# A change to a kernel

A Trainium2 kernel in raw Bass. Each change is traced through the code before it is run; then its result is given, and at the end why.

## The inputs

The reference program's inputs, by name, type and shape:

~~~text
x: float32 [12500, 128]
src: int32 [212500]
dst: int32 [212500]
edge_attr_50: float32 [212500, 50]
edge_weight: float32 [212500]
L0_gnn_mlp_w1: float32 [50, 128]
L0_gnn_mlp_b1: float32 [128]
L0_gnn_mlp_w2: float32 [128, 128]
L0_gnn_mlp_b2: float32 [128]
L0_gnn_lin1_w: float32 [128, 128]
L0_gnn_lin2_w: float32 [128, 128]
L0_gnn_lin2_b: float32 [128]
L0_gnn_lin_w: float32 [128, 128]
L0_gnn_lin_b: float32 [128]
~~~

## The kernel

This version passes the check below.

~~~python
import numpy as np
import concourse.bass as bass
from concourse import mybir
from contextlib import ExitStack
NODES = 12500
EDGES = 212500
D = 128
NG = 50
TILE = 128
NT = -(-EDGES // TILE)
QT = 4
QE = QT * TILE
NQ = -(-NT // QT)
WIN = 64
WIDE = 512
NWIDE = -(-NODES // WIDE)
CHQ = 4
NCH = -(-NQ // CHQ)
LN2 = float(np.log(2.0))
CLAMP = 40.0
EPS = 1e-5
MAGIC = 12582912.0
NNT = -(-NODES // TILE)
NNC = -(-NODES // 512)
def quad(q):
    t0 = q * QT
    n = min(QT, NT - t0)
    last = min(TILE, EDGES - (t0 + n - 1) * TILE)
    return t0, n, last
def gnn_kernel(nc, x, x_t, src_t, dst_t, dbase, ew_t, attr_t, w1, b1, w2, b2, lin1, lin2, lin2b, lin, linb, cen, win, out):
    f32, bf16, i32 = mybir.dt.float32, mybir.dt.bfloat16, mybir.dt.int32
    ALU = mybir.AluOpType
    ACT = mybir.ActivationFunctionType
    XG_N, TB_N, X1_N, OH_N = 6, 4, 3, 3
    AT_N = 3
    xp = nc.dram_tensor("xp_scratch", (NODES, D), f32, kind="Internal").ap()
    ctx = ExitStack()
    with ctx:
        def sb(name, shape, dt=f32):
            return ctx.enter_context(nc.sbuf_tensor(name, shape, dt))
        def ps(name):
            return ctx.enter_context(nc.psum_tensor(name, [128, 512], f32))
        def sem(name):
            return ctx.enter_context(nc.semaphore(name))
        AG = sb("AG", [128, NWIDE * WIDE])
        X = sb("X", [128, NNT * D])
        IX = sb("IX", [128, NT], i32)
        DI = sb("DI", [128, NT], i32)
        REL = sb("REL", [128, NT])
        CC = sb("CC", [128, NT])
        CK = sb("CK", [128, NT])
        BI = sb("BI", [128, NQ], i32)
        BF = sb("BF", [128, NQ])
        W1 = sb("W1", [NG, D])
        W2 = sb("W2", [D, D])
        L1 = sb("L1", [D, D])
        L2 = sb("L2", [D, D])
        L3 = sb("L3", [D, D])
        CEN = sb("CEN", [D, D])
        WI = sb("WI", [128, WIDE])
        B1 = sb("B1", [128, 2])
        B3 = sb("B3", [128, 2])
        ones = sb("ones", [128, 128], bf16)
        VB = sb("VB", [128, NT], bf16)
        FT = sb("FT", [1, NT], i32)
        FL = sb("FL", [1, 1], i32)
        IX1 = sb("IX1", [128, 1], i32)
        D1 = sb("D1", [128, 2])
        C1 = sb("C1", [128, 1])
        BP = [sb(f"BP{i}", [128, 512], bf16) for i in range(2)]
        BR = [sb(f"BR{i}", [128, 2, D]) for i in range(2)]
        AT = [sb(f"AT{i}", [NG, CHQ * QE]) for i in range(AT_N)]
        TB = [sb(f"TB{i}", [128, 512]) for i in range(TB_N)]
        XG = [sb(f"XG{i}", [128, 512]) for i in range(XG_N)]
        OH = [sb(f"OH{i}", [128, QT, WIN]) for i in range(OH_N)]
        HALF = sb("HALF", [128, 1])
        ST = sb("ST", [128, NNT, 6])
        MV = sb("MV", [128, NNT, 2])
        RV = sb("RV", [128, NNT])
        RS = sb("RS", [128, NNT])
        RT = sb("RT", [128, NNT])
        PX = [ps(f"PX{i}") for i in range(X1_N)]
        PW = [ps(f"PW{i}") for i in range(2)]
        PA = [ps(f"PA{i}") for i in range(2)]
        s_wt = sem("s_wt")
        s_tb = sem("s_tb")
        s_dx = sem("s_dx")
        s_xt = [sem(f"s_xt{i}") for i in range(7)]
        s_xn = [sem(f"s_xn{i}") for i in range(7)]
        s_v = sem("s_v")
        s_bp = sem("s_bp")
        s_cw = sem("s_cw")
        s_cst = sem("s_cst")
        s_sin = sem("s_sin")
        s_mv = sem("s_mv")
        s_rl = sem("s_rl")
        s_rs = sem("s_rs")
        s_ce = sem("s_ce")
        s_re = sem("s_re")
        s_pp = sem("s_pp")
        s_xe = sem("s_xe")
        s_xs = [sem(f"s_xs{i}") for i in range(4)]
        s_ag = sem("s_ag")
        s_at = [sem(f"s_at{i}") for i in range(AT_N)]
        s_x1 = sem("s_x1")
        s_cl = sem("s_cl")
        s_ex = sem("s_ex")
        s_ln = sem("s_ln")
        s_h = sem("s_h")
        s_w = sem("s_w")
        s_oh = sem("s_oh")
        s_g = [[sem(f"s_g{i}_{k}") for k in range(QT)] for i in range(XG_N)]
        s_m = sem("s_m")
        s_sc = sem("s_sc")
        s_ac = sem("s_ac")
        s_f1 = sem("s_f1")
        s_fc = sem("s_fc")
        s_fx = sem("s_fx")
        s_fl = sem("s_fl")
        s_fh = sem("s_fh")
        s_f2 = sem("s_f2")
        s_fo = sem("s_fo")
        s_vb = sem("s_vb")
        s_fp = sem("s_fp")
        s_ft = sem("s_ft")
        s_za = sem("s_za")
        s_zg = sem("s_zg")
        s_out = [sem(f"s_out{i}") for i in range(4)]
        def nodes(c):
            n0 = c * 512
            w = min(512, NODES - n0)
            return n0, w, [(o, min(TILE, w - o)) for o in range(0, w, TILE)]
        XC = 4
        NXC = -(-NNC // XC)
        def xchunk(j):
            n0 = j * XC * 512
            return n0, min(XC * 512, NODES - n0)
        BATCH = 5
        NBAT = -(-NNC // BATCH)
        first = ExitStack()
        block = first.enter_context(nc.Block())
        @block.sync
        def _(e):
            e.dma_start(CEN[:, :], cen).then_inc(s_wt, 16)
            e.dma_start(L1[:, :], lin1).then_inc(s_wt, 16)
            e.dma_start(CC[:, :], ew_t).then_inc(s_tb, 16)
            e.dma_start(B1[:, 0:1], b1.rearrange("(p a) -> p a", a=1)).then_inc(s_wt, 16)
            e.dma_start(B3[:, 0:1], lin2b.rearrange("(p a) -> p a", a=1)).then_inc(s_wt, 16)
            for i, b in enumerate((b2, linb)):
                e.dma_start(BR[i][:, 0, :], b.partition_broadcast(128)).then_inc(s_wt, 16)
            for j in range(NXC):
                n0, w = xchunk(j)
                e.dma_start(AG[:, n0:n0 + w], x_t[:, n0:n0 + w]).then_inc(s_xt[j], 16)
                full = w // TILE
                e.dma_start(X[:, n0:n0 + full * TILE].rearrange("p (t d) -> p t d", d=D),
                            x[n0:n0 + full * TILE, :].rearrange("(t p) d -> p t d", p=TILE)).then_inc(s_xn[j], 16)
                if w % TILE:
                    m = w % TILE
                    n1 = n0 + full * TILE
                    e.dma_start(X[0:m, n1:n1 + D], x[n1:n1 + m, :]).then_inc(s_xn[j], 16)
            e.dma_start(IX[:, :], src_t).then_inc(s_dx, 16)
            e.dma_start(DI[:, :], dst_t).then_inc(s_dx, 16)
            e.dma_start(BI[:, :], dbase.partition_broadcast(128)).then_inc(s_dx, 16)
            e.dma_start(W1[:, :], w1).then_inc(s_dx, 16)
            e.dma_start(W2[:, :], w2).then_inc(s_dx, 16)
            e.dma_start(WI[:, :], win).then_inc(s_dx, 16)
            e.dma_start(L2[:, :], lin2).then_inc(s_dx, 16)
            e.dma_start(L3[:, :], lin).then_inc(s_dx, 16)
            def load(k):
                e0 = k * CHQ * QE
                w = min(CHQ * QE, EDGES - e0)
                if k >= AT_N:
                    e.wait_ge(s_x1, min(NQ, (k - AT_N + 1) * CHQ))
                e.dma_start(AT[k % AT_N][:, 0:w], attr_t[:, e0:e0 + w]).then_inc(s_at[k % AT_N], 16)
            for k in range(AT_N):
                load(k)
            for c in range(NNC):
                n0, w, tiles = nodes(c)
                e.wait_ge(s_xe, c + 1)
                full = w // TILE
                slot = XG[c % 4]
                e.dma_start(xp[n0:n0 + full * TILE, :].rearrange("(t p) d -> p t d", p=TILE),
                            slot[:, 0:full * D].rearrange("p (t d) -> p t d", d=D)).then_inc(s_xs[c % 4], 16)
                if w % TILE:
                    n1 = n0 + full * TILE
                    e.dma_start(xp[n1:n1 + w % TILE, :],
                                slot[0:w % TILE, full * D:full * D + D]).then_inc(s_xs[c % 4], 16)
            for k in range(AT_N, NCH):
                load(k)
        @block.gpsimd
        def _(e):
            for c in range(NNC):
                n0, w, _ = nodes(c)
                e.wait_ge(s_ce, c + 1)
                e.memset(AG[:, n0:n0 + WIDE], 0.0).then_inc(s_ag, 1)
            e.wait_ge(s_dx, 128)
            for i in range(4):
                n = len(range(i, NNC, 4))
                e.wait_ge(s_xs[i], 16 * n + (16 if (NNC - 1) % 4 == i and NODES % TILE else 0))
            for q in range(NQ):
                t0, n, last = quad(q)
                if q >= XG_N:
                    e.wait_ge(s_sc, q - XG_N + 1)
                for k in range(n):
                    p = last if k == n - 1 else TILE
                    e.indirect_dma_start(XG[q % XG_N][0:p, k * D:(k + 1) * D], None, xp,
                                         bass.IndirectOffsetOnAxis(ap=IX[0:p, t0 + k:t0 + k + 1], axis=0)
                                         ).then_inc(s_g[q % XG_N][k], 16)
        @block.scalar
        def _(e):
            e.wait_ge(s_cst, 1)
            e.wait_ge(s_cw, 1)
            e.activation(CK[:, :], CK[:, :], ACT.Sin, scale=float(np.pi)).then_inc(s_sin, 1)
            def rstd(b):
                t0, t1 = b * BATCH * 4, min(NNT, (b + 1) * BATCH * 4)
                e.wait_ge(s_mv, b + 1)
                e.activation(RV[:, t0:t1], RV[:, t0:t1], ACT.Ln).then_inc(s_rl, 1)
                e.wait_ge(s_rl, b + 1)
                e.activation(RS[:, t0:t1], RV[:, t0:t1], ACT.Exp, scale=-0.5).then_inc(s_rs, 1)
            e.preload_act_table_set("natural_log_exp_and_others")
            for c in range(NNC):
                n0, w, _ = nodes(c)
                e.wait_ge(s_ce, c + 1)
                if c >= 4:
                    e.wait_ge(s_pp, c - 3)
                e.activation(TB[c % 4][:, 0:w], PX[c % 3][:, 0:w], ACT.Relu).then_inc(s_re, 1)
                if c == 0:
                    rstd(0)
                elif c % BATCH == 2 and c // BATCH + 1 < NBAT:
                    rstd(c // BATCH + 1)
            for q in range(NQ):
                t0, n, last = quad(q)
                w = (n - 1) * TILE + last
                T = TB[q % TB_N]
                e.wait_ge(s_cl, q + 1)
                e.activation(T[:, 0:w], T[:, 0:w], ACT.Exp).then_inc(s_ex, 1)
                e.wait_ge(s_ex, q + 1)
                e.activation(T[:, 0:w], T[:, 0:w], ACT.Ln, scale=0.5, bias=HALF[:, :]).then_inc(s_ln, 1)
        @block.vector
        def _(e):
            chain = [0]
            def link(ins):
                chain[0] += 1
                ins.then_inc(s_v, 1)
                e.wait_ge(s_v, chain[0])
            e.memset(HALF[:, :], 0.5).then_inc(s_cst, 1)
            e.memset(ones[:, :], 1.0).then_inc(s_cst, 1)
            for i in range(2):
                link(e.memset(BP[i][:, :], 0.0))
            e.wait_ge(s_tb, 16)
            link(e.tensor_scalar(CK[:, :], CC[:, :], 0.05, MAGIC, ALU.mult, ALU.add))
            link(e.tensor_scalar_add(CK[:, :], CK[:, :], -MAGIC))
            e.scalar_tensor_tensor(out=CK[:, :], in0=CC[:, :], scalar=0.05, in1=CK[:, :],
                                   op0=ALU.mult, op1=ALU.subtract).then_inc(s_cw, 1)
            e.wait_ge(s_wt, 96)
            for i in range(2):
                for k in range(3):
                    r = BR[i][32 * k:32 * k + 1, :, :]
                    dst = BP[i][32 * k:32 * k + 1, 0:D]
                    link(e.tensor_copy(dst, r[:, 0, :]))
                    for _ in range(k):
                        link(e.tensor_tensor(r[:, 1, :], r[:, 0, :], dst, ALU.subtract))
                        link(e.tensor_copy(r[:, 0, :], r[:, 1, :]))
                        link(e.tensor_copy(dst, r[:, 0, :]))
                    link(e.tensor_copy(BP[i][32 * k:32 * k + 1, D:2 * D], dst))
                    link(e.tensor_copy(BP[i][32 * k:32 * k + 1, 2 * D:4 * D], BP[i][32 * k:32 * k + 1, 0:2 * D]))
            e.tensor_scalar_add(B1[:, 1:2], B1[:, 0:1], -LN2)
            e.tensor_scalar_add(B3[:, 1:2], B3[:, 0:1], -LN2).then_inc(s_bp, 1)
            e.wait_ge(s_bp, 1)
            def stats(b):
                t0, t1 = b * BATCH * 4, min(NNT, (b + 1) * BATCH * 4)
                for t in range(t0, t1):
                    m = min(TILE, NODES - t * TILE)
                    j = t // (4 * XC)
                    if t % (4 * XC) == 0:
                        n0, w = xchunk(j)
                        e.wait_ge(s_xn[j], 32 if w % TILE else 16)
                    if t == t0 and b == NBAT - 1:
                        link(e.memset(ST[:, t1 - 1, :], 1.0))
                    ins = e.bn_stats(ST[0:m, t, :], X[0:m, t * D:(t + 1) * D])
                link(ins)
                for t in range(t0, t1):
                    ins = e.bn_aggr(MV[:, t, :], ST[:, t, :])
                link(ins)
                link(e.tensor_scalar_add(RT[:, t0:t1], MV[:, t0:t1, 1], EPS))
                e.tensor_copy(RV[:, t0:t1], RT[:, t0:t1]).then_inc(s_mv, 1)
            def newton(b):
                t0, t1 = b * BATCH * 4, min(NNT, (b + 1) * BATCH * 4)
                e.wait_ge(s_rs, b + 1)
                link(e.tensor_tensor(RV[:, t0:t1], RS[:, t0:t1], RS[:, t0:t1], ALU.mult))
                link(e.tensor_tensor(RV[:, t0:t1], RV[:, t0:t1], RT[:, t0:t1], ALU.mult))
                link(e.tensor_scalar(RV[:, t0:t1], RV[:, t0:t1], -0.5, 1.5, ALU.mult, ALU.add))
                link(e.tensor_tensor(RS[:, t0:t1], RS[:, t0:t1], RV[:, t0:t1], ALU.mult))
            stats(0)
            for c in range(NNC):
                n0, w, tiles = nodes(c)
                b = c // BATCH
                if c % BATCH == 0:
                    if b + 1 < NBAT:
                        stats(b + 1)
                    newton(b)
                e.wait_ge(s_pp, c + 1)
                if c >= 4:
                    e.wait_ge(s_xs[c % 4], 16 * (c // 4))
                full = w // TILE
                t0 = c * 4
                slot = XG[c % 4]
                ins = e.tensor_tensor(slot[:, 0:full * D].rearrange("p (t d) -> p t d", d=D),
                                      PW[c % 2][:, 0:full * D].rearrange("p (t d) -> p t d", d=D),
                                      RS[:, t0:t0 + full].unsqueeze(2).to_broadcast([128, full, D]), ALU.mult)
                if w % TILE:
                    m = w % TILE
                    ins = e.tensor_scalar(slot[0:m, full * D:full * D + D], PW[c % 2][0:m, full * D:full * D + D],
                                          RS[0:m, t0 + full:t0 + full + 1], None, ALU.mult)
                ins.then_inc(s_xe, 1)
            e.wait_ge(s_sin, 1)
            link(e.tensor_tensor(CK[:, :], CK[:, :], CK[:, :], ALU.mult))
            link(e.tensor_scalar(CC[:, :], CK[:, :], -1.0, 1.0, ALU.mult, ALU.add))
            e.wait_ge(s_dx, 128)
            e.tensor_copy(BF[:, :], BI[:, :])
            link(e.tensor_copy(REL[:, :], DI[:, :]))
            nf = NT // QT
            rel = REL[:, 0:nf * QT].rearrange("p (q t) -> p q t", t=QT)
            link(e.tensor_tensor(rel, rel, BF[:, 0:nf].unsqueeze(2).to_broadcast([128, nf, QT]), ALU.subtract))
            if NT % QT:
                link(e.tensor_scalar(REL[:, nf * QT:NT], REL[:, nf * QT:NT], BF[:, nf:nf + 1], None, ALU.subtract))
            tail = EDGES - (NT - 1) * TILE
            link(e.memset(CK[:, NT - 1:NT], 0.0))
            for p, a, b in ((TILE, 0, NT - 1), (tail, NT - 1, NT)):
                link(e.tensor_scalar(CK[0:p, a:b], REL[0:p, a:b], WIN - 0.5, None, ALU.is_gt))
                link(e.scalar_tensor_tensor(out=CK[0:p, a:b], in0=REL[0:p, a:b], scalar=-0.5, in1=CK[0:p, a:b],
                                            op0=ALU.is_lt, op1=ALU.add))
            link(e.tensor_copy(VB[:, :], CK[:, :]))
            e.tensor_tensor(CK[:, :], CK[:, :], CC[:, :], ALU.mult).then_inc(s_vb, 1)
            for j, a in enumerate(range(0, NT, 512)):
                b = min(NT, a + 512)
                e.wait_ge(s_fp, j + 1)
                e.tensor_copy(FT[:, a:b], PA[j % 2][0:1, 0:b - a]).then_inc(s_ft, 1)
            e.wait_ge(s_ft, j + 1)
            link(e.tensor_reduce(FL[:, :], FT[:, :], mybir.AxisListType.X, ALU.max))
            e.wait_ge(s_ag, NNC)
            for i in range(NQ + 5):
                q = i - 1
                if 0 <= q < NQ:
                    t0, n, last = quad(q)
                    w = (n - 1) * TILE + last
                    e.wait_ge(s_ln, q + 1)
                    T = TB[q % TB_N]
                    e.scalar_tensor_tensor(out=T[:, 0:w], in0=PX[q % X1_N][:, 0:w], scalar=B1[:, 1:2],
                                           in1=T[:, 0:w], op0=ALU.add, op1=ALU.max).then_inc(s_h, 1)
                q = i
                if q < NQ:
                    t0, n, last = quad(q)
                    w = (n - 1) * TILE + last
                    e.wait_ge(s_x1, q + 1)
                    if q >= TB_N:
                        e.wait_ge(s_w, q - TB_N + 1)
                    e.tensor_scalar(TB[q % TB_N][:, 0:w], PX[q % X1_N][:, 0:w], B1[:, 0:1], CLAMP,
                                    ALU.add, ALU.min).then_inc(s_cl, 1)
                q = i - 3
                if 0 <= q < NQ:
                    t0, n, last = quad(q)
                    if q >= OH_N:
                        e.wait_ge(s_sc, q - OH_N + 1)
                    for k in range(n):
                        p = last if k == n - 1 else TILE
                        ins = e.tensor_scalar(OH[q % OH_N][0:p, k, :], WI[0:p, 0:WIN], REL[0:p, t0 + k:t0 + k + 1],
                                              CC[0:p, t0 + k:t0 + k + 1], ALU.is_equal, ALU.mult)
                    ins.then_inc(s_oh, 1)
                    e.wait_ge(s_w, q + 1)
                    for k in range(n):
                        e.wait_ge(s_g[q % XG_N][k], 16 * (q // XG_N + 1))
                    p = last if n == 1 else TILE
                    assert n == 1 or last == TILE
                    G = XG[q % XG_N][0:p, 0:n * D]
                    e.tensor_tensor(G, PW[q % 2][0:p, 0:n * D], G, ALU.mult).then_inc(s_m, 1)
                q = i - 5
                if 0 <= q < NQ:
                    e.wait_ge(s_sc, q + 1)
                    if q:
                        e.wait_ge(s_ac, q)
                    base = e.value_load(BI[0:1, q:q + 1], min_val=0, max_val=NODES - 1)
                    A = AG[:, bass.ds(base, WIN)]
                    e.tensor_tensor(A, A, PA[q % 2][:, 0:WIN], ALU.add).then_inc(s_ac, 1)
            e.wait_ge(s_ac, NQ)
        @block.tensor
        def _(e):
            def center(c):
                n0, w, _ = nodes(c)
                if c % XC == 0:
                    e.wait_ge(s_xt[c // XC], 16)
                if c >= 3:
                    e.wait_ge(s_re, c - 2)
                e.matmul(PX[c % 3][:, 0:w], CEN[:, :], AG[:, n0:n0 + w], start=True, stop=True).then_inc(s_ce, 1)
            e.wait_ge(s_wt, 96)
            center(0)
            for c in range(NNC):
                if c + 1 < NNC:
                    center(c + 1)
                n0, w, tiles = nodes(c)
                e.wait_ge(s_re, c + 1)
                if c >= 2:
                    e.wait_ge(s_xe, c - 1)
                for k, (o, m) in enumerate(tiles):
                    ins = e.matmul(PW[c % 2][0:m, k * D:(k + 1) * D], TB[c % 4][:, o:o + m], L1[:, :],
                                   start=True, stop=True)
                ins.then_inc(s_pp, 1)
            e.wait_ge(s_dx, 128)
            e.wait_ge(s_bp, 1)
            e.wait_ge(s_cst, 2)
            e.wait_ge(s_vb, 1)
            for j, a in enumerate(range(0, NT, 512)):
                b = min(NT, a + 512)
                if j >= 2:
                    e.wait_ge(s_ft, j - 1)
                e.matmul(PA[j % 2][0:1, 0:b - a], ones[:, 0:1], VB[:, a:b], start=True, stop=True).then_inc(s_fp, 1)
            e.wait_ge(s_ft, j + 1)
            for i in range(NQ + 5):
                q = i
                if q < NQ:
                    t0, n, last = quad(q)
                    w = (n - 1) * TILE + last
                    k = q // CHQ
                    e.wait_ge(s_at[k % AT_N], 16 * (k // AT_N + 1))
                    if q < X1_N:
                        e.wait_ge(s_re, NNC)
                    else:
                        e.wait_ge(s_h, q - X1_N + 1)
                    o = (q % CHQ) * QE
                    e.matmul(PX[q % X1_N][:, 0:w], W1[:, :], AT[k % AT_N][:, o:o + w], start=True,
                             stop=True).then_inc(s_x1, 1)
                q = i - 2
                if 0 <= q < NQ:
                    t0, n, last = quad(q)
                    e.wait_ge(s_h, q + 1)
                    if q >= 2:
                        e.wait_ge(s_m, q - 1)
                    else:
                        e.wait_ge(s_xe, NNC)
                    p = last if n == 1 else TILE
                    P = PW[q % 2]
                    e.matmul(P[0:p, 0:n * D], ones[:, 0:p], BP[0][:, 0:n * D], start=True, stop=False)
                    for k in range(n):
                        ins = e.matmul(P[0:p, k * D:(k + 1) * D], TB[q % TB_N][:, k * TILE:k * TILE + p], W2[:, :],
                                       start=False, stop=(k == n - 1))
                    ins.then_inc(s_w, 1)
                q = i - 4
                if 0 <= q < NQ:
                    t0, n, last = quad(q)
                    e.wait_ge(s_m, q + 1)
                    e.wait_ge(s_oh, q + 1)
                    if q >= 2:
                        e.wait_ge(s_ac, q - 1)
                    for k in range(n):
                        p = last if k == n - 1 else TILE
                        ins = e.matmul(PA[q % 2][:, 0:WIN], XG[q % XG_N][0:p, k * D:(k + 1) * D],
                                       OH[q % OH_N][0:p, k, :], start=(k == 0), stop=(k == n - 1))
                    ins.then_inc(s_sc, 1)
        first.close()
        tail = EDGES - (NT - 1) * TILE
        flagged = nc.values_load(FL[0:1, 0:1], min_val=0, max_val=TILE)
        with nc.If(flagged > 0):
            nc.vector.tensor_copy(REL[:, :], DI[:, :])
            nc.all_engine_barrier()
            def fix(t, p):
                i = nc.sync.dma_start(AT[0][:, 0:p], attr_t[:, bass.ds(t * TILE, p)])
                i.then_inc(s_za, 16)
                nc.sync.wait_ge(s_za, 16)
                nc.sync.sem_clear(s_za)
                nc.vector.tensor_copy(IX1[:, :], IX[:, bass.ds(t, 1)])
                nc.vector.tensor_copy(D1[:, 0:1], REL[:, bass.ds(t, 1)])
                nc.vector.tensor_copy(C1[:, :], CK[:, bass.ds(t, 1)])
                nc.all_engine_barrier()
                g = nc.gpsimd.indirect_dma_start(XG[0][0:p, 0:D], None, xp,
                                                 bass.IndirectOffsetOnAxis(ap=IX1[0:p, 0:1], axis=0))
                g.then_inc(s_zg, 16)
                nc.gpsimd.wait_ge(s_zg, 16)
                nc.gpsimd.dma_reset(range(s_zg.num, s_zg.num + 1))
                nc.gpsimd.sem_clear(s_zg)
                nc.tensor.matmul(PX[0][:, 0:p], W1[:, :], AT[0][:, 0:p], start=True, stop=True)
                nc.all_engine_barrier()
                T = TB[0][:, 0:p]
                nc.vector.tensor_scalar(T, PX[0][:, 0:p], B1[:, 0:1], CLAMP, ALU.add, ALU.min)
                nc.all_engine_barrier()
                nc.scalar.activation(T, T, ACT.Exp)
                nc.all_engine_barrier()
                nc.scalar.activation(T, T, ACT.Ln, scale=0.5, bias=HALF[:, :])
                nc.all_engine_barrier()
                nc.vector.scalar_tensor_tensor(out=T, in0=PX[0][:, 0:p], scalar=B1[:, 1:2], in1=T,
                                               op0=ALU.add, op1=ALU.max)
                nc.all_engine_barrier()
                nc.tensor.matmul(PW[0][0:p, 0:D], ones[:, 0:p], BP[0][:, 0:D], start=True, stop=False)
                nc.tensor.matmul(PW[0][0:p, 0:D], T, W2[:, :], start=False, stop=True)
                nc.all_engine_barrier()
                nc.vector.tensor_tensor(XG[0][0:p, 0:D], PW[0][0:p, 0:D], XG[0][0:p, 0:D], ALU.mult)
                nc.all_engine_barrier()
                with nc.Fori(0, NWIDE) as j:
                    nc.vector.tensor_scalar(TB[1][0:p, :], WI[0:p, :], D1[0:p, 0:1], C1[0:p, 0:1],
                                            ALU.is_equal, ALU.mult)
                    nc.all_engine_barrier()
                    nc.tensor.matmul(PA[0][:, :], XG[0][0:p, 0:D], TB[1][0:p, :], start=True, stop=True)
                    nc.vector.tensor_scalar_add(D1[:, 1:2], D1[:, 0:1], -float(WIDE))
                    nc.all_engine_barrier()
                    A = AG[:, bass.ds(j * WIDE, WIDE)]
                    nc.vector.tensor_tensor(A, A, PA[0][:, :], ALU.add)
                    nc.vector.tensor_copy(D1[:, 0:1], D1[:, 1:2])
                    nc.all_engine_barrier()
            with nc.Fori(0, NT - 1) as t:
                found = nc.values_load(FT[0:1, bass.ds(t, 1)], min_val=0, max_val=TILE)
                with nc.If(found > 0):
                    fix(t, TILE)
            found = nc.values_load(FT[0:1, NT - 1:NT], min_val=0, max_val=TILE)
            with nc.If(found > 0):
                fix(NT - 1, tail)
            nc.all_engine_barrier()
        block = ctx.enter_context(nc.Block())
        @block.sync
        def _(e):
            for c in range(NNC):
                n0, w, tiles = nodes(c)
                e.wait_ge(s_fo, c + 1)
                full = w // TILE
                e.dma_start(out[n0:n0 + full * TILE, :].rearrange("(t p) d -> p t d", p=TILE),
                            X[:, n0:n0 + full * TILE].rearrange("p (t d) -> p t d", d=D)).then_inc(s_out[c % 4], 16)
                if w % TILE:
                    n1 = n0 + full * TILE
                    e.dma_start(out[n1:n1 + w % TILE, :], X[0:w % TILE, n1:n1 + D]).then_inc(s_out[c % 4], 16)
            for i in range(4):
                e.wait_ge(s_out[i], 16 * len(range(i, NNC, 4)) + (16 if (NNC - 1) % 4 == i and NODES % TILE else 0))
        @block.scalar
        def _(e):
            for c in range(NNC):
                n0, w, _ = nodes(c)
                T = TB[c % TB_N]
                e.wait_ge(s_fc, c + 1)
                e.activation(T[:, 0:w], T[:, 0:w], ACT.Exp).then_inc(s_fx, 1)
                e.wait_ge(s_fx, c + 1)
                e.activation(T[:, 0:w], T[:, 0:w], ACT.Ln, scale=0.5, bias=HALF[:, :]).then_inc(s_fl, 1)
        @block.vector
        def _(e):
            for c in range(NNC + 2):
                if c < NNC:
                    n0, w, _ = nodes(c)
                    e.wait_ge(s_f1, c + 1)
                    if c >= TB_N:
                        e.wait_ge(s_f2, c - TB_N + 1)
                    e.tensor_scalar(TB[c % TB_N][:, 0:w], PX[c % X1_N][:, 0:w], B3[:, 0:1], CLAMP,
                                    ALU.add, ALU.min).then_inc(s_fc, 1)
                k = c - 1
                if 0 <= k < NNC:
                    n0, w, _ = nodes(k)
                    e.wait_ge(s_fl, k + 1)
                    T = TB[k % TB_N]
                    e.scalar_tensor_tensor(out=T[:, 0:w], in0=PX[k % X1_N][:, 0:w], scalar=B3[:, 1:2],
                                           in1=T[:, 0:w], op0=ALU.add, op1=ALU.max).then_inc(s_fh, 1)
                k = c - 2
                if 0 <= k < NNC:
                    n0, w, _ = nodes(k)
                    full = w // TILE
                    e.wait_ge(s_f2, k + 1)
                    V = X[:, n0:n0 + full * TILE]
                    ins = e.tensor_tensor(V, PW[k % 2][:, 0:full * D], V, ALU.add)
                    if w % TILE:
                        m = w % TILE
                        V = X[0:m, n0 + full * TILE:n0 + full * TILE + D]
                        ins = e.tensor_tensor(V, PW[k % 2][0:m, full * D:full * D + D], V, ALU.add)
                    ins.then_inc(s_fo, 1)
        @block.tensor
        def _(e):
            for c in range(NNC + 1):
                if c < NNC:
                    n0, w, _ = nodes(c)
                    if c >= X1_N:
                        e.wait_ge(s_fh, c - X1_N + 1)
                    e.matmul(PX[c % X1_N][:, 0:w], L2[:, :], AG[:, n0:n0 + w], start=True, stop=True).then_inc(s_f1, 1)
                k = c - 1
                if k >= 0:
                    n0, w, tiles = nodes(k)
                    e.wait_ge(s_fh, k + 1)
                    if k >= 2:
                        e.wait_ge(s_fo, k - 1)
                    P = PW[k % 2]
                    for j, (o, m) in enumerate(tiles):
                        e.matmul(P[0:m, j * D:(j + 1) * D], ones[:, 0:m], BP[1][:, 0:D], start=True, stop=False)
                        ins = e.matmul(P[0:m, j * D:(j + 1) * D], TB[k % TB_N][:, o:o + m], L3[:, :],
                                       start=False, stop=True)
                    ins.then_inc(s_f2, 1)
def kernel(**inputs):
    import numpy as _np
    import concourse.bacc as _bacc
    from concourse import mybir as _mybir
    from concourse.bass_utils import run_bass_kernel_spmd as _run
    def tiles(a):
        a = _np.asarray(a)
        a = _np.concatenate([a, _np.zeros(NT * TILE - EDGES, a.dtype)])
        return _np.ascontiguousarray(a.reshape(NT, TILE).T)
    g = {k: _np.asarray(v) for k, v in inputs.items()}
    arrays = {
        "x": g["x"],
        "x_t": _np.ascontiguousarray(g["x"].T),
        "src_t": tiles(g["src"]),
        "dst_t": tiles(g["dst"]),
        "dbase": _np.ascontiguousarray(g["dst"][::QE]),
        "ew_t": tiles(g["edge_weight"]),
        "attr_t": _np.ascontiguousarray(g["edge_attr_50"].T),
        "w1": g["L0_gnn_mlp_w1"],
        "b1": g["L0_gnn_mlp_b1"],
        "w2": g["L0_gnn_mlp_w2"],
        "b2": g["L0_gnn_mlp_b2"],
        "lin1": g["L0_gnn_lin1_w"],
        "lin2": g["L0_gnn_lin2_w"],
        "lin2b": g["L0_gnn_lin2_b"],
        "lin": g["L0_gnn_lin_w"],
        "linb": g["L0_gnn_lin_b"],
        "cen": (_np.eye(D) - 1.0 / D).astype(_np.float32),
        "win": _np.tile(_np.arange(WIDE, dtype=_np.float32), (TILE, 1)),
    }
    nc = _bacc.Bacc("TRN2", target_bir_lowering=False, num_devices=1)
    args = {n: nc.dram_tensor(n, a.shape, _mybir.dt.from_np(a.dtype), kind="ExternalInput").ap()
            for n, a in arrays.items()}
    args["out"] = nc.dram_tensor("out", (NODES, D), _mybir.dt.float32, kind="ExternalOutput").ap()
    gnn_kernel(nc, **args)
    r = _run(nc, [arrays], core_ids=[0])
    return r.results[0]["out"]
~~~

## The check

Each version is built for the chip and then run in the instruction-level simulator with its race detector on. The run must end, and the outputs must be finite and agree with the reference within bounds. A version can fail by a data race, a semaphore race, a deadlock, NaN or inf, wrong values, a read of memory that it has not written, or a refusal by the build. The simulator fills memory that was never written with NaN and refuses most reads of bytes that still belong to an earlier tile.

## Change 1, to the kernel above

~~~diff
--- before.py
+++ after.py
@@ -22,12 +22,19 @@
 MAGIC = 12582912.0
 NNT = -(-NODES // TILE)
 NNC = -(-NODES // 512)
+MARGIN = 4
+def done_by(c):
+    return NQ - 1 if c == NNC - 1 else min(NQ - 1, -(-(c + 1) * 512 * EDGES // (NODES * QE)) + MARGIN)
+def starts(c):
+    return done_by(c) + 6
+STEPS = NQ + 10
+AT_STEP = {starts(c): c for c in range(NNC)}
 def quad(q):
     t0 = q * QT
     n = min(QT, NT - t0)
     last = min(TILE, EDGES - (t0 + n - 1) * TILE)
     return t0, n, last
-def gnn_kernel(nc, x, x_t, src_t, dst_t, dbase, ew_t, attr_t, w1, b1, w2, b2, lin1, lin2, lin2b, lin, linb, cen, win, out):
+def gnn_kernel(nc, x, x_t, src_t, dst_t, dbase, ew_t, attr_t, w1, b1, w2, b2, lin1, lin2, lin2b, lin, linb, cen, win, due, out):
     f32, bf16, i32 = mybir.dt.float32, mybir.dt.bfloat16, mybir.dt.int32
     ALU = mybir.AluOpType
     ACT = mybir.ActivationFunctionType
@@ -51,6 +58,9 @@
         CK = sb("CK", [128, NT])
         BI = sb("BI", [128, NQ], i32)
         BF = sb("BF", [128, NQ])
+        FM = sb("FM", [1, 2])
+        TF = sb("TF", [128, 512])
+        DUE = TF[0:1, 0:NQ]
         W1 = sb("W1", [NG, D])
         W2 = sb("W2", [D, D])
         L1 = sb("L1", [D, D])
@@ -61,7 +71,9 @@
         B1 = sb("B1", [128, 2])
         B3 = sb("B3", [128, 2])
         ones = sb("ones", [128, 128], bf16)
-        VB = sb("VB", [128, NT], bf16)
+        SCR = sb("SCR", [128, -(-NT // 2)])
+        ST = SCR[:, 0:NNT * 6].rearrange("p (t s) -> p t s", s=6)
+        VB = SCR[:, :].bitcast(bf16)[:, 0:NT]
         FT = sb("FT", [1, NT], i32)
         FL = sb("FL", [1, 1], i32)
         IX1 = sb("IX1", [128, 1], i32)
@@ -74,7 +86,6 @@
         XG = [sb(f"XG{i}", [128, 512]) for i in range(XG_N)]
         OH = [sb(f"OH{i}", [128, QT, WIN]) for i in range(OH_N)]
         HALF = sb("HALF", [128, 1])
-        ST = sb("ST", [128, NNT, 6])
         MV = sb("MV", [128, NNT, 2])
         RV = sb("RV", [128, NNT])
         RS = sb("RS", [128, NNT])
@@ -82,6 +93,7 @@
         PX = [ps(f"PX{i}") for i in range(X1_N)]
         PW = [ps(f"PW{i}") for i in range(2)]
         PA = [ps(f"PA{i}") for i in range(2)]
+        PF = ps("PF")
         s_wt = sem("s_wt")
         s_tb = sem("s_tb")
         s_dx = sem("s_dx")
@@ -124,6 +136,7 @@
         s_fp = sem("s_fp")
         s_ft = sem("s_ft")
         s_za = sem("s_za")
+        s_zb = sem("s_zb")
         s_zg = sem("s_zg")
         s_out = [sem(f"s_out{i}") for i in range(4)]
         def nodes(c):
@@ -164,6 +177,7 @@
             e.dma_start(W1[:, :], w1).then_inc(s_dx, 16)
             e.dma_start(W2[:, :], w2).then_inc(s_dx, 16)
             e.dma_start(WI[:, :], win).then_inc(s_dx, 16)
+            e.dma_start(DUE, due.rearrange("(a q) -> a q", a=1)).then_inc(s_dx, 16)
             e.dma_start(L2[:, :], lin2).then_inc(s_dx, 16)
             e.dma_start(L3[:, :], lin).then_inc(s_dx, 16)
             def load(k):
@@ -185,15 +199,32 @@
                     n1 = n0 + full * TILE
                     e.dma_start(xp[n1:n1 + w % TILE, :],
                                 slot[0:w % TILE, full * D:full * D + D]).then_inc(s_xs[c % 4], 16)
+            def store(c):
+                n0, w, tiles = nodes(c)
+                e.wait_ge(s_fo, c + 1)
+                full = w // TILE
+                e.dma_start(out[n0:n0 + full * TILE, :].rearrange("(t p) d -> p t d", p=TILE),
+                            X[:, n0:n0 + full * TILE].rearrange("p (t d) -> p t d", d=D)).then_inc(s_out[c % 4], 16)
+                if w % TILE:
+                    n1 = n0 + full * TILE
+                    e.dma_start(out[n1:n1 + w % TILE, :], X[0:w % TILE, n1:n1 + D]).then_inc(s_out[c % 4], 16)
+            c = 0
             for k in range(AT_N, NCH):
                 load(k)
+                while c < NNC and (k - AT_N) * CHQ >= starts(c) + 6:
+                    store(c)
+                    c += 1
+            for c in range(c, NNC):
+                store(c)
+            for i in range(4):
+                e.wait_ge(s_out[i], 16 * len(range(i, NNC, 4)) + (16 if (NNC - 1) % 4 == i and NODES % TILE else 0))
         @block.gpsimd
         def _(e):
             for c in range(NNC):
                 n0, w, _ = nodes(c)
                 e.wait_ge(s_ce, c + 1)
                 e.memset(AG[:, n0:n0 + WIDE], 0.0).then_inc(s_ag, 1)
-            e.wait_ge(s_dx, 128)
+            e.wait_ge(s_dx, 144)
             for i in range(4):
                 n = len(range(i, NNC, 4))
                 e.wait_ge(s_xs[i], 16 * n + (16 if (NNC - 1) % 4 == i and NODES % TILE else 0))
@@ -228,14 +259,23 @@
                     rstd(0)
                 elif c % BATCH == 2 and c // BATCH + 1 < NBAT:
                     rstd(c // BATCH + 1)
-            for q in range(NQ):
-                t0, n, last = quad(q)
-                w = (n - 1) * TILE + last
-                T = TB[q % TB_N]
-                e.wait_ge(s_cl, q + 1)
-                e.activation(T[:, 0:w], T[:, 0:w], ACT.Exp).then_inc(s_ex, 1)
-                e.wait_ge(s_ex, q + 1)
-                e.activation(T[:, 0:w], T[:, 0:w], ACT.Ln, scale=0.5, bias=HALF[:, :]).then_inc(s_ln, 1)
+            for i in range(STEPS):
+                q = i
+                if q < NQ:
+                    t0, n, last = quad(q)
+                    w = (n - 1) * TILE + last
+                    T = TB[q % TB_N]
+                    e.wait_ge(s_cl, q + 1)
+                    e.activation(T[:, 0:w], T[:, 0:w], ACT.Exp).then_inc(s_ex, 1)
+                    e.wait_ge(s_ex, q + 1)
+                    e.activation(T[:, 0:w], T[:, 0:w], ACT.Ln, scale=0.5, bias=HALF[:, :]).then_inc(s_ln, 1)
+                if i - 1 in AT_STEP:
+                    c = AT_STEP[i - 1]
+                    n0, w, _ = nodes(c)
+                    e.wait_ge(s_fc, c + 1)
+                    e.activation(TF[:, 0:w], TF[:, 0:w], ACT.Exp).then_inc(s_fx, 1)
+                    e.wait_ge(s_fx, c + 1)
+                    e.activation(TF[:, 0:w], TF[:, 0:w], ACT.Ln, scale=0.5, bias=HALF[:, :]).then_inc(s_fl, 1)
         @block.vector
         def _(e):
             chain = [0]
@@ -316,7 +356,7 @@
             e.wait_ge(s_sin, 1)
             link(e.tensor_tensor(CK[:, :], CK[:, :], CK[:, :], ALU.mult))
             link(e.tensor_scalar(CC[:, :], CK[:, :], -1.0, 1.0, ALU.mult, ALU.add))
-            e.wait_ge(s_dx, 128)
+            e.wait_ge(s_dx, 144)
             e.tensor_copy(BF[:, :], BI[:, :])
             link(e.tensor_copy(REL[:, :], DI[:, :]))
             nf = NT // QT
@@ -337,9 +377,12 @@
                 e.wait_ge(s_fp, j + 1)
                 e.tensor_copy(FT[:, a:b], PA[j % 2][0:1, 0:b - a]).then_inc(s_ft, 1)
             e.wait_ge(s_ft, j + 1)
-            link(e.tensor_reduce(FL[:, :], FT[:, :], mybir.AxisListType.X, ALU.max))
+            link(e.tensor_reduce(FM[:, 0:1], FT[:, :], mybir.AxisListType.X, ALU.max))
+            link(e.tensor_tensor(DUE, BF[0:1, :], DUE, ALU.is_lt))
+            link(e.tensor_reduce(FM[:, 1:2], DUE, mybir.AxisListType.X, ALU.max))
+            link(e.tensor_tensor(FL[:, :], FM[:, 0:1], FM[:, 1:2], ALU.max))
             e.wait_ge(s_ag, NNC)
-            for i in range(NQ + 5):
+            for i in range(STEPS):
                 q = i - 1
                 if 0 <= q < NQ:
                     t0, n, last = quad(q)
@@ -382,7 +425,31 @@
                     base = e.value_load(BI[0:1, q:q + 1], min_val=0, max_val=NODES - 1)
                     A = AG[:, bass.ds(base, WIN)]
                     e.tensor_tensor(A, A, PA[q % 2][:, 0:WIN], ALU.add).then_inc(s_ac, 1)
-            e.wait_ge(s_ac, NQ)
+                if i - 1 in AT_STEP:
+                    c = AT_STEP[i - 1]
+                    n0, w, _ = nodes(c)
+                    e.wait_ge(s_f1, c + 1)
+                    if c:
+                        e.wait_ge(s_f2, c)
+                    e.tensor_scalar(TF[:, 0:w], PF[:, 0:w], B3[:, 0:1], CLAMP, ALU.add, ALU.min).then_inc(s_fc, 1)
+                if i - 2 in AT_STEP:
+                    c = AT_STEP[i - 2]
+                    n0, w, _ = nodes(c)
+                    e.wait_ge(s_fl, c + 1)
+                    e.scalar_tensor_tensor(out=TF[:, 0:w], in0=PF[:, 0:w], scalar=B3[:, 1:2], in1=TF[:, 0:w],
+                                           op0=ALU.add, op1=ALU.max).then_inc(s_fh, 1)
+                if i - 4 in AT_STEP:
+                    c = AT_STEP[i - 4]
+                    n0, w, _ = nodes(c)
+                    full = w // TILE
+                    e.wait_ge(s_f2, c + 1)
+                    V = X[:, n0:n0 + full * TILE]
+                    ins = e.tensor_tensor(V, PF[:, 0:full * D], V, ALU.add)
+                    if w % TILE:
+                        m = w % TILE
+                        V = X[0:m, n0 + full * TILE:n0 + full * TILE + D]
+                        ins = e.tensor_tensor(V, PF[0:m, full * D:full * D + D], V, ALU.add)
+                    ins.then_inc(s_fo, 1)
         @block.tensor
         def _(e):
             def center(c):
@@ -405,7 +472,7 @@
                     ins = e.matmul(PW[c % 2][0:m, k * D:(k + 1) * D], TB[c % 4][:, o:o + m], L1[:, :],
                                    start=True, stop=True)
                 ins.then_inc(s_pp, 1)
-            e.wait_ge(s_dx, 128)
+            e.wait_ge(s_dx, 144)
             e.wait_ge(s_bp, 1)
             e.wait_ge(s_cst, 2)
             e.wait_ge(s_vb, 1)
@@ -415,7 +482,7 @@
                     e.wait_ge(s_ft, j - 1)
                 e.matmul(PA[j % 2][0:1, 0:b - a], ones[:, 0:1], VB[:, a:b], start=True, stop=True).then_inc(s_fp, 1)
             e.wait_ge(s_ft, j + 1)
-            for i in range(NQ + 5):
+            for i in range(STEPS):
                 q = i
                 if q < NQ:
                     t0, n, last = quad(q)
@@ -456,6 +523,21 @@
                         ins = e.matmul(PA[q % 2][:, 0:WIN], XG[q % XG_N][0:p, k * D:(k + 1) * D],
                                        OH[q % OH_N][0:p, k, :], start=(k == 0), stop=(k == n - 1))
                     ins.then_inc(s_sc, 1)
+                if i in AT_STEP:
+                    c = AT_STEP[i]
+                    n0, w, _ = nodes(c)
+                    e.wait_ge(s_ac, done_by(c) + 1)
+                    e.wait_ge(s_fo, c)
+                    e.matmul(PF[:, 0:w], L2[:, :], AG[:, n0:n0 + w], start=True, stop=True).then_inc(s_f1, 1)
+                if i - 3 in AT_STEP:
+                    c = AT_STEP[i - 3]
+                    n0, w, tiles = nodes(c)
+                    e.wait_ge(s_fh, c + 1)
+                    for j, (o, m) in enumerate(tiles):
+                        e.matmul(PF[0:m, j * D:(j + 1) * D], ones[:, 0:m], BP[1][:, 0:D], start=True, stop=False)
+                        ins = e.matmul(PF[0:m, j * D:(j + 1) * D], TF[:, o:o + m], L3[:, :],
+                                       start=False, stop=True)
+                    ins.then_inc(s_f2, 1)
         first.close()
         tail = EDGES - (NT - 1) * TILE
         flagged = nc.values_load(FL[0:1, 0:1], min_val=0, max_val=TILE)
@@ -513,78 +595,53 @@
             with nc.If(found > 0):
                 fix(NT - 1, tail)
             nc.all_engine_barrier()
-        block = ctx.enter_context(nc.Block())
-        @block.sync
-        def _(e):
-            for c in range(NNC):
-                n0, w, tiles = nodes(c)
-                e.wait_ge(s_fo, c + 1)
+            def close(n0, w):
                 full = w // TILE
-                e.dma_start(out[n0:n0 + full * TILE, :].rearrange("(t p) d -> p t d", p=TILE),
-                            X[:, n0:n0 + full * TILE].rearrange("p (t d) -> p t d", d=D)).then_inc(s_out[c % 4], 16)
-                if w % TILE:
-                    n1 = n0 + full * TILE
-                    e.dma_start(out[n1:n1 + w % TILE, :], X[0:w % TILE, n1:n1 + D]).then_inc(s_out[c % 4], 16)
-            for i in range(4):
-                e.wait_ge(s_out[i], 16 * len(range(i, NNC, 4)) + (16 if (NNC - 1) % 4 == i and NODES % TILE else 0))
-        @block.scalar
-        def _(e):
-            for c in range(NNC):
-                n0, w, _ = nodes(c)
-                T = TB[c % TB_N]
-                e.wait_ge(s_fc, c + 1)
-                e.activation(T[:, 0:w], T[:, 0:w], ACT.Exp).then_inc(s_fx, 1)
-                e.wait_ge(s_fx, c + 1)
-                e.activation(T[:, 0:w], T[:, 0:w], ACT.Ln, scale=0.5, bias=HALF[:, :]).then_inc(s_fl, 1)
-        @block.vector
-        def _(e):
-            for c in range(NNC + 2):
-                if c < NNC:
-                    n0, w, _ = nodes(c)
-                    e.wait_ge(s_f1, c + 1)
-                    if c >= TB_N:
-                        e.wait_ge(s_f2, c - TB_N + 1)
-                    e.tensor_scalar(TB[c % TB_N][:, 0:w], PX[c % X1_N][:, 0:w], B3[:, 0:1], CLAMP,
-                                    ALU.add, ALU.min).then_inc(s_fc, 1)
-                k = c - 1
-                if 0 <= k < NNC:
-                    n0, w, _ = nodes(k)
-                    e.wait_ge(s_fl, k + 1)
-                    T = TB[k % TB_N]
-                    e.scalar_tensor_tensor(out=T[:, 0:w], in0=PX[k % X1_N][:, 0:w], scalar=B3[:, 1:2],
-                                           in1=T[:, 0:w], op0=ALU.add, op1=ALU.max).then_inc(s_fh, 1)
-                k = c - 2
-                if 0 <= k < NNC:
-                    n0, w, _ = nodes(k)
-                    full = w // TILE
-                    e.wait_ge(s_f2, k + 1)
-                    V = X[:, n0:n0 + full * TILE]
-                    ins = e.tensor_tensor(V, PW[k % 2][:, 0:full * D], V, ALU.add)
-                    if w % TILE:
-                        m = w % TILE
-                        V = X[0:m, n0 + full * TILE:n0 + full * TILE + D]
-                        ins = e.tensor_tensor(V, PW[k % 2][0:m, full * D:full * D + D], V, ALU.add)
-                    ins.then_inc(s_fo, 1)
-        @block.tensor
-        def _(e):
-            for c in range(NNC + 1):
-                if c < NNC:
-                    n0, w, _ = nodes(c)
-                    if c >= X1_N:
-                        e.wait_ge(s_fh, c - X1_N + 1)
-                    e.matmul(PX[c % X1_N][:, 0:w], L2[:, :], AG[:, n0:n0 + w], start=True, stop=True).then_inc(s_f1, 1)
-                k = c - 1
-                if k >= 0:
-                    n0, w, tiles = nodes(k)
-                    e.wait_ge(s_fh, k + 1)
-                    if k >= 2:
-                        e.wait_ge(s_fo, k - 1)
-                    P = PW[k % 2]
-                    for j, (o, m) in enumerate(tiles):
-                        e.matmul(P[0:m, j * D:(j + 1) * D], ones[:, 0:m], BP[1][:, 0:D], start=True, stop=False)
-                        ins = e.matmul(P[0:m, j * D:(j + 1) * D], TB[k % TB_N][:, o:o + m], L3[:, :],
-                                       start=False, stop=True)
-                    ins.then_inc(s_f2, 1)
+                m = w % TILE
+                R = TB[1]
+                nc.sync.dma_start(R[:, 0:full * D].rearrange("p (t d) -> p t d", d=D),
+                                  x[bass.ds(n0, full * TILE), :].rearrange("(t p) d -> p t d", p=TILE)
+                                  ).then_inc(s_za, 16)
+                if m:
+                    nc.sync.dma_start(R[0:m, full * D:full * D + D], x[bass.ds(n0 + full * TILE, m), :]
+                                      ).then_inc(s_zb, 16)
+                    nc.sync.wait_ge(s_zb, 16)
+                nc.sync.wait_ge(s_za, 16)
+                nc.sync.sem_clear(s_za)
+                nc.tensor.matmul(PF[:, 0:w], L2[:, :], AG[:, bass.ds(n0, w)], start=True, stop=True)
+                nc.all_engine_barrier()
+                T = TF[:, 0:w]
+                nc.vector.tensor_scalar(T, PF[:, 0:w], B3[:, 0:1], CLAMP, ALU.add, ALU.min)
+                nc.all_engine_barrier()
+                nc.scalar.activation(T, T, ACT.Exp)
+                nc.all_engine_barrier()
+                nc.scalar.activation(T, T, ACT.Ln, scale=0.5, bias=HALF[:, :])
+                nc.all_engine_barrier()
+                nc.vector.scalar_tensor_tensor(out=T, in0=PF[:, 0:w], scalar=B3[:, 1:2], in1=T,
+                                               op0=ALU.add, op1=ALU.max)
+                nc.all_engine_barrier()
+                parts = [(k, TILE) for k in range(full)] + ([(full, m)] if m else [])
+                for k, p in parts:
+                    nc.tensor.matmul(PW[0][0:p, k * D:(k + 1) * D], ones[:, 0:p], BP[1][:, 0:D],
+                                     start=True, stop=False)
+                    nc.tensor.matmul(PW[0][0:p, k * D:(k + 1) * D], TF[:, k * TILE:k * TILE + p], L3[:, :],
+                                     start=False, stop=True)
+                nc.all_engine_barrier()
+                for a, b, p in [(0, full * D, TILE)] + ([(full * D, full * D + D, m)] if m else []):
+                    nc.vector.tensor_tensor(R[0:p, a:b], PW[0][0:p, a:b], R[0:p, a:b], ALU.add)
+                nc.all_engine_barrier()
+                nc.sync.dma_start(out[bass.ds(n0, full * TILE), :].rearrange("(t p) d -> p t d", p=TILE),
+                                  R[:, 0:full * D].rearrange("p (t d) -> p t d", d=D)).then_inc(s_za, 16)
+                if m:
+                    nc.sync.dma_start(out[bass.ds(n0 + full * TILE, m), :], R[0:m, full * D:full * D + D]
+                                      ).then_inc(s_zb, 16)
+                    nc.sync.wait_ge(s_zb, 32)
+                nc.sync.wait_ge(s_za, 16)
+                nc.sync.sem_clear(s_za)
+                nc.all_engine_barrier()
+            with nc.Fori(0, NODES // 512) as c:
+                close(c * 512, 512)
+            close(NODES // 512 * 512, NODES % 512)
 def kernel(**inputs):
     import numpy as _np
     import concourse.bacc as _bacc
@@ -613,6 +670,7 @@
         "lin": g["L0_gnn_lin_w"],
         "linb": g["L0_gnn_lin_b"],
         "cen": (_np.eye(D) - 1.0 / D).astype(_np.float32),
+        "due": _np.array([512 * sum(done_by(c) < q for c in range(NNC - 1)) for q in range(NQ)], _np.float32),
         "win": _np.tile(_np.arange(WIDE, dtype=_np.float32), (TILE, 1)),
     }
     nc = _bacc.Bacc("TRN2", target_bir_lowering=False, num_devices=1)
~~~

### Trace

1. Hunks in order.
- Constants: `MARGIN`, `done_by`, `starts`, `STEPS = NQ + 10`, `AT_STEP`; new argument `due`.
- SBUF: new `FM` [1,2] and `TF` [128,512]; `DUE` is a view of `TF`. `ST` and `VB` become views of one `SCR`.
- PSUM: new bank `PF`. Semaphore: new `s_zb`.
- Sync: one more load on `s_dx`; output stores move into the first block, interleaved with `load(k)`.
- gpsimd, vector, tensor: `s_dx` waits go from 128 to 144.
- Scalar: the loop runs `STEPS` and does Exp/Ln on `TF`.
- Vector: `FL` is built from `FM`; the loop runs `STEPS` with three output stages.
- Tensor: the loop runs `STEPS` with two output stages.
- Fallback: `close()` recomputes all chunks; the old second Block is removed.
- Host: the `due` array.

2. Constants by hand. 1660·128 = 212480 < 212500, so NT = 1661, and NQ = ceil(1661/4) = 416. NNC = 25. The quotient (c+1)·512·212500/(12500·512) is exactly 17(c+1). Hence done_by(0) = 21, done_by(1) = 38, done_by(12) = 225, done_by(23) = 408 + 4 = 412 and done_by(24) = 415 by the special case. Starts are 27, 44, ..., 231, ..., 418, 421. Keys are distinct. STEPS = 426, and the last stage falls at 421 + 4 = 425, inside the loop.
The spacing is 17 everywhere except between the last two chunks, where it is 3. That needs a check against the pipeline depth (step 7).

3. Space. Does the new layout fit? Removed: `VB` 3322 and `ST` 98·6·4 = 2352, together 5674 bytes. Added: `SCR` 831·4 = 3324, `TF` 2048 and `FM` 8, together 5380. The partition total falls by 294 bytes before padding. PSUM is 3 + 2 + 2 + 1 = 8 banks of 2 KiB, and the Trainium skill's PSUM page gives eight banks per partition. `s_zb` brings the kernel's semaphores to about 88; the core has 256, of which some are reserved. Space closes.

4. Does sharing `SCR` destroy statistics? `ST` is written by `bn_stats` and read by `bn_aggr`, and each batch ends in `link(ins)`. `VB` is written by `link(e.tensor_copy(VB[:, :], CK[:, :]))` on the same engine, after all `newton` and projection steps. Tensor reads `VB` only after `s_vb`. The views fit: 588 of 831 floats, and 1661 of 1662 bf16 elements. This closes.

5. `DUE`: who writes it first? The DMA into `TF[0:1, 0:416]` is one of nine loads on `s_dx`; 9·16 = 144, and all three waiters ask for 144, the full total. The comparison writes `DUE` under `link`, the reductions follow under `link`, and `FL` takes the larger of the two flags, at most 128. `TF` is next written by the vector engine at step 28. In `due[q]`, the counted chunks have done_by < q, so a base below 512·count raises the flag. That matches the intent.

6. An ordinary output chunk, c = 0. Tensor step 27: `e.wait_ge(s_ac, done_by(c) + 1)` asks 22. The vector engine produces the 22nd at its step 26 (q = 21), fed by tensor step 25. `e.wait_ge(s_fo, c)` asks 0. The PF matmul raises `s_f1` to 1.
Vector step 28 clamps into `TF`; scalar step 28 does Exp and Ln; vector step 29 raises `s_fh`; tensor step 30 writes PF again and raises `s_f2`; vector step 31 waits `s_f2` ≥ 1 and raises `s_fo` to 1.
Chunk 1 starts at tensor step 44 and asks `s_fo` ≥ 1, which chunk 0's addition raises at vector step 31. Middle chunk 12 at step 231 asks 12; chunk 11 started at 214, its `s_f2` matmuls are at tensor step 217 and its addition is at vector step 218. Both close because 17 exceeds the pipeline depth of 4.

7. The last pair. Can chunk 24 start while chunk 23 is still in the pipe? Chunk 23 starts at 418, so its second matmul group, under `if i - 3 in AT_STEP`, is reached at tensor step 421. Chunk 24, under `if i in AT_STEP`, is also reached at tensor step 421.
The two blocks appear in this order in the loop body:
`if i in AT_STEP:` ... `e.wait_ge(s_fo, c)` ... then `if i - 3 in AT_STEP:` ... `ins.then_inc(s_f2, 1)`.
At step 421 the tensor engine first executes `wait_ge(s_fo, 24)`. The value 24 needs one increment from each of chunks 0 to 23. Chunk 23's increment comes from vector step 422, `if i - 4 in AT_STEP`, after `e.wait_ge(s_f2, c + 1)` with c = 23, which asks `s_f2` ≥ 24. The 24th `s_f2` increment is attached to the tensor matmuls standing after the blocked wait in step 421.
Does anything else raise `s_fo` or `s_f2`? The old second Block, their only other user, is deleted, and `close()` touches neither. The tensor stream cannot pass its own wait, so the cycle is tensor(`s_fo`) → vector(`s_f2`) → the same tensor stream, later. It does not depend on timing or input data.

8. Does another engine stop earlier? At c = 23 the sum 12 + 408 quads is done in time: `s_ac` ≥ 413 comes at vector step 417. For c = 24, `s_ac` ≥ 416 comes at vector step 420, so that wait closes. The vector engine at step 422 has finished chunk 24's predecessors but first meets `if i - 1 in AT_STEP` with c = 24, and waits `s_f1` ≥ 25, which the blocked tensor engine also withholds. Scalar then waits on `s_fc`, and sync on `s_fo`. All halt.

9. Stores among loads: does sync starve `AT` earlier? Store c is issued after `load(k)` with 4(k − 3) ≥ starts(c) + 6. For c = 0, k ≥ 12 (36 ≥ 33), and loads cover quads to 51, while chunk 0's `s_fo` comes at step 31. No starvation.

10. Earlier faults of another kind? AG's chunk is read after its accumulations by `s_ac`; later windows begin at or beyond `due` when unflagged. PF is one bank handed over by `s_f1`, `s_fh`, `s_f2` and `s_fo` between engines. `TF` passes vector–scalar–vector under `s_fc`, `s_fl`, then tensor under `s_fh`, and its rewrite waits `s_f2` ≥ c. In `close()`, which stands inside the flagged branch, transfers and engine stages are separated by semaphore waits and barriers. No competing fault was found.

11. Weighing. The certain fault is the wait at tensor step 421: `wait_ge(s_fo, 24)` precedes the only matmuls that allow the 24th increment. It is met on every schedule, once nearly all chunks are finished. The expected result is a hang, reported by the simulator stopping.

Verdict before the run: it deadlocks (chance of passing: 3 in 100).

### Result

The version deadlocked.

~~~text
DeadlockException: Deadlock detected!
simulate(): machine quiescent with 42 timeline(s) still parked — deadlock:
  core 0 I-21650: parked on SemWait { wait: SyncWait { sync_type: semaphore, id: 171, ant_name: Some("s_f1"), wait_mode: sem_ge_imm, wait_value: Some(25), wait_reg: None }, receive_overhead_ns: 11 }
  core 0 I-29218: parked on SemWait { wait: SyncWait { sync_type: semaphore, id: 177, ant_name: Some("s_fo"), wait_mode: sem_ge_imm, wait_value: Some(24), wait_reg: None }, receive_overhead_ns: 29 }
[cut]
~~~

## Trying a fix

Step 7 of the trace found this: `s_fo` ≥ 24 is tensor's wait at step 421. The `s_f1` ≥ 25 wait is vector's at step 422, named in step 8. Swapping the tensor blocks alone would leave that cycle, so the last start must move to 422. The message is cut.

~~~diff
--- before.py
+++ after.py
@@ -27,6 +27,6 @@
     return NQ - 1 if c == NNC - 1 else min(NQ - 1, -(-(c + 1) * 512 * EDGES // (NODES * QE)) + MARGIN)
 def starts(c):
-    return done_by(c) + 6
-STEPS = NQ + 10
+    return done_by(c) + (7 if c == NNC - 1 else 6)
+STEPS = NQ + 11
 AT_STEP = {starts(c): c for c in range(NNC)}
 def quad(q):
~~~

Tensor now issues chunk 23's second group at step 421, vector adds at 422, and tensor's step 422 can then pass `s_fo` ≥ 24. Vector meets `s_f1` ≥ 25 only at 423. Chunk 24's addition falls at 426, inside 427 steps on all three engines. `done_by` and `due` stay unchanged, and no memory is added. The remaining risk is a race or a wrong value in the new stages or in `close()` that the hang hid. Chance of passing: 87 in 100.

The patched version passed the check.

The run confirms that the patched version ends with right values; it was not run on a chip. The patch cures the fault. It gives up one step in the start of chunk 24. "the last start must move to 422" is too strong: reordering the blocks on both tensor and vector would break the cycle too. The orders that the patch keeps still fail at a spacing of 3, which `MARGIN = 5` would bring back. The two printed lines name no engine, and sync's `store(23)` also asks `s_fo` ≥ 24; that the printed wait is tensor's is read from the code.

## Why change 1 failed

The deciding rule is from the code: a stream cannot pass its own wait, so an increment that the wait needs must not depend on a later instruction of that stream. Before the change the output pass ran in a separate Block over `PX` and `PW`. The L2 matmul of chunk c waited only for `s_fh` of chunk c - 3, whose L2 matmul stood earlier in the tensor stream. A chip would hang too (not run).

The trace in hindsight. The forecast was right, and step 7 decided it.

Step 8 saw the vector wait on `s_f1` ≥ 25 but treated it only as a consequence. With the tensor order alone repaired it would still close a cycle, since the `i - 4` addition of chunk 23 stands behind it. The patched version keeps both orders and moves the starts of chunks 23 and 24 four steps apart, which frees both streams.

False: step 8, "At c = 23 the sum 12 + 408 quads": done_by(23) + 1 is 413. Also false: step 8, "The vector engine at step 422 has finished chunk 24's predecessors": the addition of chunk 23 stands later in step 422, behind the wait on `s_f1`. Step 5, "the reductions follow under `link`", is false for one of the two: the reduction of `FT` stands before the comparison. Nothing turns on it.

Step 10's clean findings for AG, `PF` and `TF` in the main path agree with the patched version, which alters only the last start and the step count. The `close()` path is settled by no printed run.

To carry over. When pipeline stages are placed at computed steps of one unrolled loop, find the smallest spacing between two items; compare it with the distance between two stages of one engine (here 0 and 3 on tensor, 1 and 4 on vector) wherever the newer item's wait needs the older item's later stage. If the two are equal, the older item's stage must stand before that wait in the body. If the spacing is smaller, the wait comes first whatever the order in the body, and the stream hangs.
